# A change to a kernel

A Trainium2 kernel in Tile. Each change is traced through the code before it is run; then its result is given, and at the end why.

## The kernel

This version passes the check below. Parts that the changes do not touch are left out, as marked.

~~~python
import math
from contextlib import ExitStack
import concourse.bass as bass
import concourse.tile as tile
from concourse import mybir
from concourse.bass import ds
from concourse.masks import make_identity
from concourse._compat import with_exitstack
F32 = mybir.dt.float32
BF16 = mybir.dt.bfloat16
I32 = mybir.dt.int32
AF = mybir.ActivationFunctionType
# ... lines 13 to 16 left out
P = 128
KS = 19
NO_NODE = 1 << 20
MASKED = -1.0e30
FLOOR = -1.0e29
EPS = 1e-5
SLOPE = 0.2
# ... lines 24 to 32 stand in the diff
BITS = 6
OWN = 1024
def rows_bcast(src: bass.AP, n: int) -> bass.AP:
    return bass.AP(tensor=src.tensor, offset=src.offset, ap=[[0, P], [1, n]])
def node_ranges(n: int, mean: float) -> list[tuple[int, int]]:
    wander = math.sqrt(mean - 1.0) / mean**1.5
    out = []
    for k in range(n):
# ... lines 41 to 43 left out
        out.append((max(lo, 0) if k else 0, min(hi, P)))
    out[-1] = (out[-1][0], P if out[-1][1] > P // 2 else P // 2)
    return out
def general_path(
# ... lines 48 to 51 left out
    dst: bass.AP,
# ... lines 53 to 55 left out
    bias: bass.AP,
# ... lines 57 to 63 left out
):
    nc = tc.nc
    N, D = x.shape
    E = src.shape[0]
    L, R = w_rel.shape[0], w_rel.shape[1]
    KH = D // P
    NT = -(-N // P)
    BP = -(-E // (P * KS))
    EP = BP * KS
    NB = P * BP
    HX = D + 1
    groups = [list(range(g, min(g + 4, NT))) for g in range(0, NT, 4)]
    def rows(t: int) -> int:
        return min(P, N - t * P)
    consts = ctx.enter_context(tc.tile_pool(name="consts", bufs=1))
    dram = ctx.enter_context(tc.tile_pool(name="dram", bufs=1, space=DRAM))
# ... lines 80 to 85 left out
    eps = consts.tile([P, 1], F32)
    nc.vector.memset(eps, EPS)
    etab = dram.tile([NB + P, 3 * KS], I32)
    xr = dram.tile([N, R * D], F32)
# ... lines 90 to 92 left out
    first = consts.tile([1, NT], I32)
    span_i = consts.tile([1, 1], I32)
    with tc.tile_pool(name="prep", bufs=1) as prep, \
            tc.tile_pool(name="prep_ps", bufs=1, space=PSUM) as prep_ps:
# ... lines 97 to 131 left out
        for t_, base, step, n, mult in ((begins, 0, P, NT, 0), (ends, P, P, NT, 0),
                                        (up, 1, 1, BP, BP), (down, NB, -1, BP, -BP)):
# ... lines 134 to 164 left out
    def windows(body):
        nc.vector.tensor_copy(first, first0)
        with tc.For_i(0, span, P):
            with tc.tile_pool(name="ewp", bufs=4) as ewp:
                for t in range(NT):
                    at = nc.sync.value_load(first[0:1, t:t + 1], min_val=0, max_val=NB)
# ... lines 171 to 183 left out
    def load_x(pool, ts: list[int]):
        xt = pool.tile([P, 4, D], F32, name="xt")
# ... lines 186 to 194 left out
    def normalized(pool, xt: bass.AP, n: int):
        mv = pool.tile([P, 4, 2], F32, name="mv")
# ... lines 197 to 200 left out
        rstd = pool.tile([P, 4], F32, name="rstd")
# ... lines 202 to 215 left out
    with tc.tile_pool(name="weights", bufs=2) as wp:
        def load_weights(l: int):
# ... lines 218 to 223 left out
            bb = wp.tile([P, D], F32, name="bb")
            nc.sync.dma_start(bb, rows_bcast(bias[l], D))
            return wr, wo, bb
        def transform(pool, ps_pool, t: int, ht: bass.AP, weights):
            wr, wo, bb = weights
# ... lines 229 to 240 left out
            po = ps_pool.tile([P, D], F32, name="po", bufs=2)
# ... lines 242 to 245 left out
        with tc.tile_pool(name="tw", bufs=3) as tw, \
                tc.tile_pool(name="tps", bufs=2, space=PSUM) as tps:
            for ts in groups:
                xt = load_x(tw, ts)
# ... lines 250 to 252 left out
        for l in range(L):
            if l + 1 < L:
                weights = load_weights(l + 1)
            with tc.tile_pool(name="sw", bufs=2) as sw, \
                    tc.tile_pool(name="sps", bufs=2, space=PSUM) as sps:
# ... lines 258 to 270 left out
            if l + 1 < L:
                with tc.tile_pool(name="tw", bufs=3) as tw, \
                        tc.tile_pool(name="tps", bufs=2, space=PSUM) as tps:
# ... lines 274 to 281 left out
    for to, of in ((bv_s, bv), (wq_s, wq), (wk_s, wk)):
# ... lines 283 to 285 left out
    for to, of in ((bq_s, bq), (bk_s, bk)):
# ... lines 287 to 294 left out
    with tc.tile_pool(name="hw", bufs=3) as hw, \
            tc.tile_pool(name="hps", bufs=2, space=PSUM) as hps:
        for ts in groups:
            xt = load_x(hw, ts)
# ... lines 299 to 318 left out
    with tc.tile_pool(name="aw", bufs=2) as aw, \
            tc.tile_pool(name="aps", bufs=2, space=PSUM) as aps:
        chunks = [list(range(g, min(g + 4, KS))) for g in range(0, KS, 4)]
        def attend(t: int, ew, local):
# ... lines 323 to 352 left out
            po = aps.tile([P, D], F32, name="po")
            for js in chunks:
# ... lines 355 to 358 left out
                if js[0] % 8:
                    nc.scalar.copy(ex[:, :len(js), :], pe[:, :len(js), :])
                else:
                    nc.vector.tensor_copy(ex[:, :len(js), :], pe[:, :len(js), :])
                for i, j in enumerate(js):
                    nc.tensor.matmul(po, ex[:, i, :], rows_e[:, j, :D],
                                     start=(j == 0), stop=(j == KS - 1))
            v = val[:, t, :]
            nc.vector.scalar_tensor_tensor(v, v, corr, po, op0=ALU.mult, op1=ALU.add)
        windows(attend)
    nc.vector.tensor_scalar_max(s_n, s_n, 1e-30)
    nc.vector.reciprocal(s_n, s_n)
    for ts in groups:
        for t in ts:
            nc.vector.scalar_tensor_tensor(val[:, t, :], val[:, t, :], s_n[:, t:t + 1],
                                           acc[:, t, :], op0=ALU.mult, op1=ALU.add)
# ... lines 375 to 382 left out
def kernel_body(
# ... lines 384 to 387 left out
    dst: bass.AP,
# ... lines 389 to 391 left out
    bias: bass.AP,
# ... lines 393 to 399 left out
):
    nc = tc.nc
    N, D = x.shape
    E = src.shape[0]
    L, R = w_rel.shape[0], w_rel.shape[1]
# ... lines 405 to 412 stand in the diff
    NB = -(-NC // PB)
    NW = -(-(NC - LAST) // CW) + 1
    NLONG = NC - LAST - (NW - 1) * (CW - 1)
    NS = NW - 1 - NLONG
    runs = [(0, NLONG, 0, CW), (NLONG, NS, NLONG * CW, CW - 1), (NW - 1, 1, NC - LAST, LAST)]
    sizes = [k for _, n, _, k in runs for _ in range(n)]
    first_c = [sum(sizes[:t]) for t in range(NW)]
    ranges = {k: node_ranges(k, NC * P / N) for k in (CW, CW - 1, LAST)}
    spans = {k: ranges[k][-1][1] for k in ranges}
    SEG = R * P
    WMAX = R * max(b - a for n in ranges for a, b in ranges[n])
    groups = [list(range(g, min(g + 4, NT))) for g in range(0, NT, 4)]
    def rows(t: int) -> int:
        return min(P, N - t * P)
    keep = ctx.enter_context(tc.tile_pool(name="keep", bufs=1))
    dram = ctx.enter_context(tc.tile_pool(name="tables", bufs=1, space=DRAM))
# ... lines 429 to 433 left out
    eps = keep.tile([P, 1], F32)
    nc.vector.memset(eps, EPS)
    tab = [dram.tile([N + P, 3 * D], BF16, name=f"tab{i}") for i in range(L)]
    hx = dram.tile([N + P, HX], F32, name="hx")
    xa = dram.tile([N + P, D], F32, name="xa")
    src_t = keep.tile([P, NC], I32)
    seg = keep.tile([P, NC], F32)
    seg_p = keep.tile([P, NW], F32)
    loc = keep.tile([P, NC], F32)
    loc_p = keep.tile([P, NW], F32)
    own = keep.tile([P, NC], BF16)
    lane = keep.tile([P, 1], F32)
    base = keep.tile([1, NW], F32)
    base_i = keep.tile([1, NW], I32)
# ... lines 448 to 450 left out
    def by_window(a: bass.AP):
        return [(slice(w, w + n), a[:, c:c + n * k].rearrange("p (t k) -> p t k", k=k), k)
                for w, n, c, k in runs]
    def in_front(a: bass.AP):
        for w, n, c, k in runs:
            i = 0 if w else 1
            yield (slice(w + i, w + n), a[:, c - 1 + i * k:c + (n - 1) * k:k])
    first = ctx.enter_context(ExitStack())
    nw = first.enter_context(tc.tile_pool(name="nw", bufs=3))
    with tc.tile_pool(name="prep", bufs=1) as prep, \
            tc.tile_pool(name="prep_ps", bufs=1, space=PSUM) as prep_ps:
        WL = WIDE + 2
        LB = NG // GP
        def load_edges(name: str, a: bass.AP, front: int, fill: int, eng):
            s = prep.tile([PB, NB, WL], I32, name=name)
# ... lines 466 to 472 stand in the diff
                b = 0
# ... lines 474 to 495 stand in the diff
        col = prep.tile([PB, 8], F32)
        nc.gpsimd.iota(lane, pattern=[[0, 1]], base=0, channel_multiplier=1,
                       allow_small_or_imprecise_dtypes=True)
        place, t0 = col[:, 0:1], col[:, 1:2]
        nc.vector.tensor_copy(place, lane[:PB])
        for h in range(1, GP):
            nc.vector.tensor_scalar(t0, lane[:PB], h * GK - 0.5, -float(GK), op0=ALU.is_ge,
# ... lines 503 to 506 left out
        not_last = prep.tile([PB, 1], I32)
        nc.vector.tensor_scalar(not_last, place, GK - 1.5, -1.0, op0=ALU.is_le, op1=ALU.mult)
        is_last = col[:, 2:3]
        nc.vector.tensor_single_scalar(is_last, place, GK - 1.5, op=ALU.is_ge)
        off = col[:, 3:4]
        nc.vector.tensor_scalar(off, place, float(STEP - P), float(-LEAD - OWN), op0=ALU.mult,
                                op1=ALU.add)
        low = prep.tile([PB, NB], I32)
        nc.vector.tensor_scalar(low, first_d, off, None, op0=ALU.add)
        dif = prep.tile([PB, NB, WIDE + 1], I32)
        nc.vector.tensor_tensor(dif, dst_r[:, :, 1:], dst_r[:, :, :WIDE + 1], ALU.subtract)
        ahead = prep.tile([PB, NB, WIDE], I32)
        nc.vector.tensor_tensor(ahead, dst_r[:, :, :WIDE],
                                low.unsqueeze(2).to_broadcast([PB, NB, WIDE]), ALU.subtract)
        tag = prep.tile([PB, NB, WIDE], I32)
        nc.vector.scalar_tensor_tensor(tag, ahead, 8.0, typ_r[:, :, :WIDE], op0=ALU.mult,
                                       op1=ALU.add)
        nxt = prep.tile([PB, NB, WIDE], I32)
        nc.vector.scalar_tensor_tensor(nxt, typ_r[:, :, 1:WIDE + 1], 1.0, dif[:, :, 1:],
                                       op0=ALU.add, op1=ALU.mult)
        nc.vector.scalar_tensor_tensor(tag, nxt, 512.0, tag, op0=ALU.mult, op1=ALU.add)
        word = [prep.tile([PB, NB, WIDE], I32, name=f"word{i}") for i in range(2)]
        nc.vector.scalar_tensor_tensor(word[0], src_r[:, :, :WIDE], 14, tag,
                                       op0=ALU.logical_shift_left, op1=ALU.bitwise_or)
        some = prep.tile([PB, NB, WIDE], I32)
        nc.vector.tensor_scalar(some, dif[:, :, :WIDE], 0.0, -1.0, op0=ALU.is_equal,
# ... lines 533 to 539 stand in the diff
        nc.vector.tensor_scalar(some[:, LB, :], dst_r[:, LB, :WIDE], float(N), -1.0,
                                op0=ALU.is_lt, op1=ALU.mult)
        nc.vector.tensor_tensor(word[0][:, LB, :], word[0][:, LB, :], some[:, LB, :],
                                ALU.bitwise_and)
        with tc.tile_pool(name="moves", bufs=1, space=PSUM) as mps:
            n = WIDE
            for k in range(BITS):
                a, z = word[k % 2], word[(k + 1) % 2]
                m = mps.tile([PB, NB, WIDE + 1], I32, name="m")
# ... lines 549 to 556 left out
        done = word[BITS % 2][:, :, :P]
        parts_f = {}
        for name, shift, mask in (("src", 14, (1 << 13) - 1), ("at", 0, (OWN + 63) * 8),
                                  ("rel", 0, 7), ("own", 9, 15)):
            i_ = prep.tile([PB, NB, P], I32, name=f"{name}_i")
            nc.vector.tensor_scalar(i_, done, shift, mask, op0=ALU.logical_shift_right,
                                    op1=ALU.bitwise_and)
            f = prep.tile([PB, NB, P], F32, name=f"{name}_f")
            nc.scalar.copy(f, i_)
            parts_f[name] = f
        def turned(name: str):
            for b in range(0, NB, 4):
                pt = prep_ps.tile([P, 4 * PB], F32, name="turn", bufs=3)
                c0, c1 = b * PB, min((b + 4) * PB, NC)
                for i in range(b, min(b + 4, NB)):
# ... lines 572 to 574 left out
                yield pt[:, :c1 - c0], slice(c0, c1)
        for pt, cs in turned("src"):
            nc.vector.tensor_copy(src_t[:, cs], pt)
        low_f = prep.tile([PB, NB], F32)
        nc.vector.tensor_scalar_mul(low_f, low, float(R))
        diag = prep.tile([PB, NB, PB], F32)
        nc.vector.tensor_tensor(
            diag[:PB], ident[:PB, :PB].unsqueeze(1).to_broadcast([PB, NB, PB]),
            low_f[:PB].unsqueeze(2).to_broadcast([PB, NB, PB]), ALU.mult)
# ... lines 584 to 594 left out
        for pt, cs in turned("at"):
            nc.vector.tensor_tensor(dst_t[:, cs], pt, low_b[:, cs], ALU.add)
        for pt, cs in turned("rel"):
            nc.vector.tensor_tensor(seg_t[:, cs], pt, dst_t[:, cs], ALU.add)
        for pt, cs in turned("own"):
            nc.scalar.copy(own[:, cs], pt)
        front = prep.tile([1, NW], F32)
        nc.vector.memset(front[:, 0:1], -1.0)
        for at, view, k in by_window(dst_t):
            nc.vector.tensor_scalar_mul(base[:, at], view[0:1, :, 0], 1.0 / R)
        for at, view in in_front(dst_t):
            nc.vector.tensor_scalar_mul(front[:, at], view[0:1, :], 1.0 / R)
        nc.vector.tensor_copy(base_i, base)
        b_ps = prep_ps.tile([P, NW], F32)
        nc.tensor.matmul(b_ps, ones[0:1], base, start=True, stop=True)
        base_b = prep.tile([P, NW], F32)
        nc.vector.tensor_copy(base_b, b_ps)
        seg_b = prep.tile([P, NW], F32)
        nc.vector.tensor_scalar_mul(seg_b, b_ps, float(R))
# ... lines 614 to 616 left out
        for n in ranges:
# ... lines 618 to 620 left out
            for k, (lo, hi) in enumerate(ranges[n]):
                nc.gpsimd.memset(lows[n][:, k:k + 1], float(R * lo))
                nc.gpsimd.memset(lows_n[n][:, k:k + 1], float(lo))
                nc.gpsimd.memset(wides[n][:, k:k + 1], float(R * (hi - lo)))
        over = prep.tile([P, NC], F32)
        for (at, l_v, n), (_, d_v, _), (_, sg_v, _), (_, st_v, _), (_, o_v, _) in zip(
                by_window(loc), by_window(dst_t), by_window(seg), by_window(seg_t),
                by_window(over)):
            shape = [P, at.stop - at.start, n]
            nc.vector.scalar_tensor_tensor(
                l_v, d_v, 1.0 / R, base_b[:, at].unsqueeze(2).to_broadcast(shape),
                op0=ALU.mult, op1=ALU.subtract)
            nc.vector.tensor_tensor(sg_v, st_v, seg_b[:, at].unsqueeze(2).to_broadcast(shape),
                                    ALU.subtract)
            nc.vector.tensor_tensor(sg_v, sg_v, lows[n].unsqueeze(1).to_broadcast(shape),
                                    ALU.subtract)
            nc.vector.tensor_tensor(o_v, sg_v, wides[n].unsqueeze(1).to_broadcast(shape),
                                    ALU.subtract)
        nc.vector.memset(loc_p[:, 0:1], -1.0)
        nc.vector.memset(seg_p[:, 0:1], -1.0)
        for at, view in in_front(dst_t):
            nc.vector.scalar_tensor_tensor(loc_p[:, at], view, 1.0 / R, base_b[:, at],
                                           op0=ALU.mult, op1=ALU.subtract)
        for at, view in in_front(seg_t):
# ... lines 645 to 651 stand in the diff
            nc.vector.tensor_reduce(v, a, AX.X if len(a.shape) == 2 else AX.XY, ALU.max)
            nc.vector.tensor_scalar_add(v, v, -(most + 0.5))
        def at_least(a: bass.AP, least: float):
            v = next(vs)
# ... lines 656 to 677 stand in the diff
                nc.vector.tensor_scalar(t_[:rows_, bs], ahead[:rows_, bs, end], -1.0,
                                        float(OWN + end - (P - 1)), op0=ALU.mult, op1=ALU.add)
                nc.vector.tensor_scalar(t_[:rows_, bs], t_[:rows_, bs], is_last[:rows_], None,
                                        op0=ALU.mult)
                at_most(t_[:rows_, bs], 0.0)
        if REST:
            at_most(first_d[:, LB:LB + 1], float(N - (REST - KR * P)))
        row = prep.tile([1, NW], F32)
        nc.vector.tensor_sub(row, front, base)
        at_most(row, -1.0)
        row = prep.tile([1, NW], F32)
        nc.vector.tensor_sub(row[:, :NW - 1], base[:, 1:], base[:, :NW - 1])
        at_most(row[:, :NW - 1], float(P))
        at_most(base[:, 0:1], 0.0)
        at_most(base[:, NW - 2:NW - 1], float(N - P))
        at_most(base[:, NW - 1:NW], float(N - 1))
        at_least(base[:, NW - 1:NW], float(N - spans[LAST]))
        bad = prep.tile([P, 1], F32)
        nc.vector.tensor_reduce(bad, viol, AX.X, ALU.max)
# ... lines 697 to 699 left out
        nc.vector.tensor_reduce(bad_m, bad_ps[0:1, :], AX.X, ALU.max)
        bad_f = prep.tile([1, 1], F32)
        nc.vector.tensor_single_scalar(bad_f, bad_m, 0.0, op=ALU.is_ge)
        nc.vector.tensor_copy(bad_i, bad_f)
        lane_w = prep.tile([P, 1], F32)
        nc.vector.tensor_add(lane_w, lane, base_b[:, NW - 1:NW])
# ... lines 706 to 726 stand in the diff
    zero_f = nw.tile([P, HX], F32, bufs=1)
    nc.gpsimd.memset(zero_f, 0.0)
    nc.scalar.dma_start(hx[N:N + P, :], zero_f)
    for ts in groups:
        n = len(ts)
        xt = nw.tile([P, 4, D], F32, name="xt", bufs=6)
        whole = rows(ts[-1]) == P
        if whole:
            nc.sync.dma_start(
                xt[:, :n, :],
                x[ts[0] * P:(ts[-1] + 1) * P, :].rearrange("(t p) d -> p t d", p=P))
        else:
# ... lines 739 to 745 stand in the diff
        for i in range(n):
            nc.scalar.activation(xt[:, i, :], xt[:, i, :], AF.Relu, bias=shift[:, i:i + 1],
                                 scale=rstd[:, i:i + 1])
        hml = nw.tile([P, 4, 3, D], BF16, name="hml")
        nc.scalar.copy(hml[:, :n, 0, :], xt[:, :n, :])
        nc.vector.tensor_sub(xt[:, :n, :], xt[:, :n, :], hml[:, :n, 0, :])
        nc.scalar.copy(hml[:, :n, 1, :], xt[:, :n, :])
        nc.vector.tensor_sub(hml[:, :n, 2, :], xt[:, :n, :], hml[:, :n, 1, :])
        if whole:
            r0, r1 = ts[0] * P, (ts[-1] + 1) * P
            nc.sync.dma_start(tab[0][r0:r1, :].rearrange("(t p) w -> p t w", p=P),
                              hml[:, :n].rearrange("p t s d -> p t (s d)"))
        else:
            for i, t in enumerate(ts):
                nc.sync.dma_start(tab[0][t * P:t * P + rows(t), :],
                                  hml[:rows(t), i].rearrange("p s d -> p (s d)"))
    first.close()
    def ordered_path():
# ... lines 764 to 767 left out
        k_n = cst.tile([P, NW], F32)
        loops = cst.tile([P, NW, P], BF16)
        wv_s = cst.tile([P, KH, D], F32)
        bv_s = cst.tile([P, D], F32)
        bs = path.enter_context(tc.tile_pool(name="bs", bufs=3))
        def gather(to: bass.AP, table: bass.AP, index: bass.AP):
            nc.gpsimd.indirect_dma_start(
                out=to, out_offset=None, in_=table[:N, :],
                in_offset=bass.IndirectOffsetOnAxis(ap=index, axis=0))
        def at_base(t: int, after: bass.AP):
            first = bs.tile([1, 1], I32, name="first")
            nc.vector.scalar_tensor_tensor(first, after[0:1, 0:1], 0.0, base[:, t:t + 1],
                                           op0=ALU.mult, op1=ALU.add)
            return nc.sync.value_load(first[0:1, 0:1], min_val=0,
                                      max_val=N - P if t < NW - 1 else N - 1)
        with ExitStack() as s:
            s.enter_context(tc.manual_schedule())
            wp = s.enter_context(tc.tile_pool(name="weights", bufs=1))
            mp = s.enter_context(tc.tile_pool(name="msgs", bufs=26))
            raw = s.enter_context(tc.tile_pool(name="raw", bufs=1))
            op = s.enter_context(tc.tile_pool(name="hots", bufs=2))
            xp = s.enter_context(tc.tile_pool(name="owns", bufs=1))
            ap_ = s.enter_context(tc.tile_pool(name="aggs", bufs=2))
            rp = s.enter_context(tc.tile_pool(name="rows", bufs=1))
            one = s.enter_context(tc.tile_pool(name="ones", bufs=1))
# ... lines 793 to 799 stand in the diff
                              one.tile([P, 1], F32, name=f"b{name}"),
                              one.tile([P, D], F32, name=f"u{name}"),
                              one.tile([P, 1], F32, name=f"c{name}")])
            ones_p = one.tile([P, P], F32)
            nc.vector.memset(ones_p, 1.0)
            ident_b = one.tile([P, P], BF16)
            nc.vector.tensor_copy(ident_b, ident)
            def load_weights(l: int):
                wr = wp.tile([P, KH, R, D], F32, name="wr")
# ... lines 809 to 813 left out
                bb = wp.tile([P, D], F32, name="bb")
                nc.scalar.dma_start(bb, rows_bcast(bias[l], D))
                return wr, wo, bb
            def load_head():
                nc.scalar.dma_start(wv_s, wv.rearrange("(k p) e -> p k e", p=P))
                nc.scalar.dma_start(bv_s, rows_bcast(bv, D))
                for (w, b, _, _), w_of, b_of in zip(heads, (wq, wk), (bq, bk)):
                    nc.scalar.dma_start(w, rows_bcast(w_of, D))
                    nc.scalar.dma_start(b, rows_bcast(b_of, 1))
            def turn_heads():
                for w, b, u, c in heads:
                    scr = rp.tile([P, D], F32, name="scr")
                    col = rp.tile([P, KH], F32, name="col")
                    diag = rp.tile([P, KH, P], F32, name="x_t", bufs=2)
                    pt = ops.tile([P, KH, P], F32, name="pt")
                    for h in range(KH):
                        nc.vector.scalar_tensor_tensor(
                            scr, wv_s[:, h, :], 1.0, w, op0=ALU.mult, op1=ALU.mult,
                            accum_out=col[:, h:h + 1])
# ... lines 833 to 836 left out
                    nc.scalar.copy(u, pt.rearrange("p h f -> p (h f)"))
                    nc.vector.scalar_tensor_tensor(scr, bv_s, 1.0, w, op0=ALU.mult, op1=ALU.mult,
                                                   accum_out=c)
                    nc.vector.tensor_add(c, c, b)
            raw_k = [n // 2 for n in sizes]
            raws = []
            for t in range(NW):
                c = first_c[t] + raw_k[t]
# ... lines 845 to 852 stand in the diff
                nc.scalar.activation(msg[:, 0, :], v, AF.Relu)
                yield
                nc.vector.scalar_tensor_tensor(v, v, 0.0, msg[:, 0, :], op0=ALU.max,
                                               op1=ALU.subtract)
                nc.scalar.copy(msg[:, 1, :], v)
                yield
                nc.vector.tensor_sub(msg[:, 2, :], v, msg[:, 1, :])
                yield
            def count_loops(t: int):
                n = sizes[t]
                c0 = first_c[t]
                width = max(hi - lo for lo, hi in ranges[n])
                rel = op.tile([P, CW], F32, name="rel")
                nc.vector.tensor_sub(rel[:, :n], loc[:, c0:c0 + n], lows_n[n])
                hot = op.tile([P, CW, WMAX // R], BF16, name="hot_n")
                nc.vector.tensor_tensor(
                    hot[:, :n, :width], up[:, :width].unsqueeze(1).to_broadcast([P, n, width]),
                    rel[:, :n].unsqueeze(2).to_broadcast([P, n, width]), ALU.is_equal)
                yield
                pl = ops.tile([P, P], F32, name="pl")
                for k, (lo, hi) in enumerate(ranges[n]):
                    nc.tensor.matmul(pl[:, lo:hi], own[:, c0 + k:c0 + k + 1].to_broadcast([P, P]),
                                     hot[:, k, :hi - lo], start=(k == 0), stop=(k == n - 1),
                                     skip_group_check=True)
                    if k % 2:
                        yield
                nc.scalar.copy(loops[:, t, :spans[n]], pl[:, :spans[n]])
                yield
            def own_rows(t: int, xt: bass.AP):
                m = spans[sizes[t]]
                x_t = rp.tile([P, KH, P], F32, name="x_t", bufs=2)
                by = xp.tile([P, KH, R, P], F32, name="by")
                pt = ops.tile([P, KH, P], F32, name="pt")
                for k in range(KH):
                    for i in range(3):
                        nc.tensor.matmul(pt[:, k, :m], xt[:m, i, k * P:(k + 1) * P],
                                         ident_b[:m, :m], start=(k == 0 and i == 0),
                                         stop=(k == KH - 1 and i == 2), skip_group_check=True)
                nc.scalar.copy(x_t[:, :, :m], pt[:, :, :m])
                yield x_t, by
                for r in range(R):
                    nc.vector.scalar_tensor_tensor(
                        by[:, :, r, :m], loops[:, t, :m].unsqueeze(1).to_broadcast([P, KH, m]),
                        float(r + 1), x_t[:, :, :m], op0=ALU.is_equal, op1=ALU.mult)
                    if r % 2:
                        yield x_t, by
            def evacuate(banks, half: int, ag: bass.AP, by: bass.AP):
                for h in range(KH):
                    ns = slice(half * (P // 2), (half + 1) * (P // 2))
                    nc.vector.tensor_tensor(
                        ag[:, h, :, ns], banks[half][h].rearrange("p (n r) -> p r n", r=R),
                        by[:, h, :, ns], ALU.add)
            def finish(l: int, at, x_t: bass.AP, x0, ag: bass.AP, weights, t: int):
# ... lines 906 to 916 stand in the diff
                for i in range(parts):
                    upto = len(todo) * (i + 1) // parts
                    for r, h in todo[done:upto]:
                        if r < R:
                            nc.tensor.matmul(po[:m], ag[:, h, r, :m], wr[:, h, r, :],
                                             start=(r == 0 and h == 0), stop=False,
                                             skip_group_check=True)
                        else:
                            nc.tensor.matmul(po[:m], x_t[:, h, :m], wo[:, h, :], start=False,
# ... lines 926 to 951 stand in the diff
                for c, (_, _, u, off) in enumerate(heads):
                    nc.vector.scalar_tensor_tensor(scr[:m], row[:m, :D], 1.0, u[:m], op0=ALU.mult,
                                                   op1=ALU.mult, accum_out=qk[:m, c:c + 1])
                    to = k_n[:m, t:t + 1] if c else row[:m, D:HX]
# ... lines 956 to 962 stand in the diff
            for l in range(L):
                weights = load_weights(l)
                if l == L - 1:
                    load_head()
                hots: list[tuple[bass.AP, bass.AP | None]] = []
                def make_hots():
                    i = len(hots)
                    t, k = order[i]
                    n = min(2, sizes[t] - k)
                    hot_p = None
                    if k == 0 and t > 0:
                        hot_p = op.tile([P, R], BF16, name="hot_p", bufs=3)
                        nc.vector.tensor_scalar(hot_p, up[:, :R], seg_p[:, t:t + 1], None,
                                                op0=ALU.is_equal)
                    width = R * max(hi - lo for lo, hi in ranges[sizes[t]][k:k + n])
                    pair = op.tile([P, 2, WMAX], BF16, name="hots", bufs=5)
                    nc.vector.tensor_tensor(
                        pair[:, :n, :width], up[:, :width].unsqueeze(1).to_broadcast([P, n, width]),
                        seg[:, i:i + n].unsqueeze(2).to_broadcast([P, n, width]), ALU.is_equal)
                    for j in range(n):
                        hots.append((pair[:, j, :], hot_p if j == 0 else None))
                while len(hots) < AHEAD:
# ... lines 985 to 1006 stand in the diff
                        begun = [False, False]
                        ag = ap_.tile([P, KH, R, P], F32, name="ag")
                    for b in halves:
                        if banks[b] is None:
                            banks[b] = [gps.tile([P, SEG // 2], F32, name="bank")
                                        for _ in range(KH)]
                    def add(msg, hot, lo: int, hi: int):
                        cuts = [(max(lo, b * SEG // 2), min(hi, (b + 1) * SEG // 2), b)
                                for b in range(2)]
                        cuts = [c for c in cuts if c[0] < c[1]]
                        for h in range(KH):
                            for s_ in range(3):
                                w = msg[:, s_, h * P:(h + 1) * P]
                                for a, z, b in cuts:
                                    nc.tensor.matmul(
                                        banks[b][h][:, a - b * SEG // 2:z - b * SEG // 2], w,
                                        hot[:, a - lo:z - lo],
                                        start=(not begun[b] and s_ == 0), stop=False,
# ... lines 1025 to 1036 stand in the diff
                        msg = mp.tile([P, 3, D], BF16, name="msg")
                        gather(msg.rearrange("p s d -> p (s d)"), tab[l], src_t[:, i:i + 1])
                    if len(hots) < min(i + AHEAD, len(order)):
                        make_hots()
                    hot, hot_p = hots[i]
                    if hot_p is not None:
# ... lines 1043 to 1064 stand in the diff
        with ExitStack() as s:
            mp = s.enter_context(tc.tile_pool(name="heads", bufs=48))
            ep = s.enter_context(tc.tile_pool(name="edges", bufs=6))
            cp = s.enter_context(tc.tile_pool(name="logits", bufs=2))
            rp = s.enter_context(tc.tile_pool(name="rows2", bufs=2))
            aps = s.enter_context(tc.tile_pool(name="aps", bufs=1, space=PSUM))
            NE = CW + 2
            ahead = None
            for t in range(NW):
                n, m = sizes[t], spans[sizes[t]]
                refs = [] if ahead is None else [(ahead, loc_p[:, t:t + 1])]
                for k in range(n):
# ... lines 1077 to 1079 left out
                    refs.append((msg, loc[:, c:c + 1]))
                ahead = refs[-1][0]
                mine = rp.tile([P, HX], F32, name="mine")
                refs.append((mine, lane))
                chunks = [list(range(g, min(g + 4, len(refs)))) for g in range(0, len(refs), 4)]
                sm = rp.tile([P, 8], F32, name="sm")
# ... lines 1086 to 1089 left out
                tops = rp.tile([P, 4], F32, name="tops")
                for g, js in enumerate(chunks):
                    pq = aps.tile([P, 4, P], F32, name="pq", bufs=3)
                    for i, j in enumerate(js):
                        other = ep.tile([P, P], F32, name="other")
                        nc.vector.tensor_scalar(other[:, :m], up[:, :m], refs[j][1], None,
                                                op0=ALU.not_equal)
                        if j == 0:
                            at = at_base(t, other)
                            xt = rp.tile([P, D], F32, name="xt")
                            nc.sync.dma_start(xt[:m], xa[ds(at, m), :])
                            nc.vector.tensor_add(xt[:m], xt[:m], bv_s[:m])
                            nc.sync.dma_start(mine, hx[ds(at, P), :])
                        qm = ep.tile([P, P], F32, name="qm")
                        nc.scalar.activation(qm[:, :m], other[:, :m], AF.Identity, scale=MASKED,
                                             bias=refs[j][0][:, D:HX])
# ... lines 1106 to 1108 left out
                    nc.scalar.activation(to, flat, AF.Identity, scale=SLOPE, bias=k2)
                    nc.vector.tensor_reduce(tops[:m, g:g + 1], flat, AX.X, ALU.max)
                    nc.vector.scalar_tensor_tensor(to, flat, k1, to, op0=ALU.add, op1=ALU.max)
# ... lines 1112 to 1114 left out
                nc.vector.tensor_scalar(m2, top, SLOPE, k2, op0=ALU.mult, op1=ALU.add)
# ... lines 1116 to 1138 left out
                po = aps.tile([P, D], F32, name="po")
# ... lines 1140 to 1163 left out
def kernel(**inputs):
# ... lines 1165 to 1171 left out
    for name in _INS:
# ... lines 1173 to 1176 left out
        args.append(nc.dram_tensor(f"in_{name}_dram", a.shape, _mybir.dt.from_np(a.dtype),
# ... lines 1178 to 1184 left out
~~~

## The check

Each version is built for the chip and then run in the instruction-level simulator with its race detector on. The run must end, and the outputs must be finite and agree with the reference within bounds. A version can fail by a data race, a semaphore race, a deadlock, NaN or inf, wrong values, a read of memory that it has not written, or a refusal by the build. The simulator fills memory that was never written with NaN and refuses most reads of bytes that still belong to an earlier tile. Tile gives a tile its slot at its first write; tiles of one tag take their slots in the order in which the code first writes them, while other ready work may be reordered; a deadlock over slots is found when the kernel is built.

## Change 1, to the kernel above

~~~diff
--- before.py
+++ after.py
@@ -24,9 +24,9 @@
 CW = 14
 LAST = 5
 SPREAD = 4.25
-GR = 36
-GK = 34
-GP = 3
+GE = 4336
+GK = 32
+GP = 4
 STEP = 135
 LEAD = 4
 WIDE = 191
@@ -405,8 +405,8 @@
     KH = D // P
     HX = D + 1
     NT = -(-N // P)
-    NG = E // (GR * P)
-    REST = E - NG * GR * P
+    NG = E // GE
+    REST = E - NG * GE
     KR = -(-math.ceil(REST * (1 - N / E) + 4) // P) if REST else 0
     NC = NG * GK + KR
     PB = GP * GK
@@ -466,7 +466,7 @@
             nc.vector.memset(s[:, 0, :LEAD], front)
             nc.vector.memset(s[:, LB, :], fill)
             def load(to: bass.AP, g: int, i: int, dims):
-                at = a.offset + g * GR * P + i * STEP - LEAD
+                at = a.offset + g * GE + i * STEP - LEAD
                 eng.dma_start(to, bass.AP(tensor=a.tensor, offset=at, ap=dims))
             for h in range(GP):
                 nb = (NG - h + GP - 1) // GP
@@ -474,22 +474,25 @@
                 if h == 0:
                     eng.dma_start(s[0:1, 0, LEAD:], bass.AP(
                         tensor=a.tensor, offset=a.offset, ap=[[0, 1], [1, WL - LEAD]]))
-                    load(s[1:GK, 0, :], 0, 1, [[STEP, GK - 1], [1, WL]])
+                    for i, j in ((1, GK // 2), (GK // 2, GK)):
+                        load(s[i:j, 0, :], 0, i, [[STEP, j - i], [1, WL]])
                     b = 1
                 load(s[h * GK:(h + 1) * GK, b:nb, :], b * GP + h, 0,
-                     [[STEP, GK], [GP * GR * P, nb - b], [1, WL]])
-            for i in range(KR):
-                p = NG % GP * GK + i
+                     [[STEP, GK], [GP * GE, nb - b], [1, WL]])
+            p = NG % GP * GK
+            whole = min(KR, (REST + LEAD - WL) // STEP + 1)
+            load(s[p:p + whole, LB, :], NG, 0, [[STEP, whole], [1, WL]])
+            for i in range(whole, KR):
                 n = min(WL, REST - i * STEP + LEAD)
-                load(s[p:p + 1, LB, :n], NG, i, [[0, 1], [1, n]])
+                load(s[p + i:p + i + 1, LB, :n], NG, i, [[0, 1], [1, n]])
             return s
         first_d = prep.tile([PB, NB], I32)
         nc.vector.memset(first_d, 0)
         for h in range(GP):
             nb = (NG + (1 if REST else 0) - h + GP - 1) // GP
             nc.sync.dma_start(first_d[h * GK:(h + 1) * GK, :nb], bass.AP(
-                tensor=dst.tensor, offset=dst.offset + h * GR * P,
-                ap=[[0, GK], [GP * GR * P, nb], [1, 1]]))
+                tensor=dst.tensor, offset=dst.offset + h * GE,
+                ap=[[0, GK], [GP * GE, nb], [1, 1]]))
         dst_r = load_edges("dst_r", dst, -1, N, nc.sync)
         typ_r = load_edges("typ_r", edge_type, 0, 0, nc.scalar)
         src_r = load_edges("src_r", src, -1, N, nc.scalar)
@@ -533,7 +536,7 @@
                                 op1=ALU.mult)
         nc.vector.tensor_tensor(word[0], word[0], some, ALU.bitwise_and)
         for part, m in ((slice(0, LEAD), not_first),
-                        (slice(GR * P - (GK - 1) * STEP + LEAD, WIDE), not_last)):
+                        (slice(GE - (GK - 1) * STEP + LEAD, WIDE), not_last)):
             w_ = word[0][:, :, part]
             nc.vector.tensor_tensor(w_, w_, m.unsqueeze(2).to_broadcast(
                 [PB, NB, part.stop - part.start]), ALU.bitwise_and)
@@ -645,7 +648,9 @@
             nc.vector.tensor_tensor(seg_p[:, at], view, seg_b[:, at], ALU.subtract)
         viol = prep.tile([P, 20], F32)
         nc.vector.memset(viol, -1.0)
-        vs = iter(range(20))
+        counts = viol[:PB, 17:20]
+        vs = iter(range(17))
+        ns = iter(range(3))
         def at_most(a: bass.AP, most: float):
             v = next(vs)
             v = viol[:a.shape[0], v:v + 1]
@@ -656,22 +661,26 @@
             v = viol[:a.shape[0], v:v + 1]
             nc.vector.tensor_reduce(v, a, AX.X if len(a.shape) == 2 else AX.XY, ALU.min)
             nc.vector.tensor_scalar(v, v, -1.0, least - 0.5, op0=ALU.mult, op1=ALU.add)
+        def count_of():
+            i = next(ns)
+            return counts[:, i:i + 1]
         at_most(over, -1.0)
         scr = prep.tile([P, NC], F32)
         nc.vector.scalar_tensor_tensor(scr, seg, float(-4 * OWN), seg, op0=ALU.is_gt, op1=ALU.mult)
         at_least(scr, 0.0)
         wide = prep.tile([PB, NB, WIDE], F32)
-        at_least(dif[:PB], 0.0)
-        nc.vector.tensor_tensor(wide[:PB], src_r[:PB, :, :WIDE], dst_r[:PB, :, :WIDE],
-                                ALU.is_equal)
-        nc.vector.tensor_tensor(wide[:PB], dif[:PB, :, :WIDE], wide[:PB], ALU.subtract)
-        at_most(wide[:PB], 0.0)
-        nc.vector.tensor_tensor(wide[:PB], dif[:PB, :, :WIDE], dif[:PB, :, 1:], ALU.add)
-        at_most(wide[:PB], 1.0)
+        least = prep.tile([PB, NB, WIDE + 1], F32)
+        nc.scalar.activation(least, dif, AF.Relu, scale=-1.0, accum_out=count_of())
+        nc.vector.tensor_tensor(wide, src_r[:, :, :WIDE], dst_r[:, :, :WIDE], ALU.not_equal)
+        nc.vector.scalar_tensor_tensor(wide, wide, 1.0, dif[:, :, :WIDE], op0=ALU.mult,
+                                       op1=ALU.mult, accum_out=count_of())
+        nc.vector.scalar_tensor_tensor(wide, dif[:, :, :WIDE], 1.0, dif[:, :, 1:], op0=ALU.mult,
+                                       op1=ALU.mult, accum_out=count_of())
+        nc.vector.tensor_scalar_add(counts, counts, -0.5)
         for rows_, bs in ((PB, slice(0, LB)), (NG % GP * GK + KR, slice(LB, LB + 1))):
             at_least(ahead[:rows_, bs, 0], float(OWN))
             at_most(ahead[:rows_, bs, WIDE - 1], float(OWN + (1 << BITS) - 1))
-        end = GR * P - 1 - (GK - 1) * STEP + LEAD
+        end = GE - 1 - (GK - 1) * STEP + LEAD
         for rows_, bs in ((PB, slice(0, LB)), (NG % GP * GK, slice(LB, LB + 1))):
             if rows_:
                 t_ = prep.tile([PB, NB], F32, name="t_", bufs=2)
@@ -706,21 +715,15 @@
         nc.vector.tensor_copy(last_i, lane_w)
         nc.vector.tensor_scalar_min(lane_w, lane_w, float(N - 1))
         nc.vector.tensor_copy(last_c, lane_w)
-    def split(hml: bass.AP, v: bass.AP, work: bass.AP, first: str):
-        nc.scalar.activation(hml[:, 0, :], v, AF.Relu if first == "relu" else AF.Copy)
-        nc.vector.scalar_tensor_tensor(work, v, 0.0, hml[:, 0, :], op0=ALU.max, op1=ALU.subtract)
-        nc.scalar.copy(hml[:, 1, :], work)
-        nc.vector.tensor_sub(hml[:, 2, :], work, hml[:, 1, :])
-    def statistics(pool, xt: bass.AP, n: int, m: int = P):
+    def moments(pool, xt: bass.AP, n: int, m: int = P):
         mv = pool.tile([P, 4, 2], F32, name="mv")
         for i in range(n):
             st = pool.tile([P, 6], F32, name="st")
             nc.vector.bn_stats(st[:m], xt[:m, i, :])
             nc.vector.bn_aggr(mv[:m, i, :], st[:m])
-        rstd = pool.tile([P, 4], F32, name="rstd")
-        nc.scalar.activation(rstd[:m, :n], mv[:m, :n, 1], AF.Sqrt, bias=eps[:m])
-        nc.vector.reciprocal(rstd[:m, :n], rstd[:m, :n])
-        return mv, rstd
+        std = pool.tile([P, 4], F32, name="std")
+        nc.scalar.activation(std[:m, :n], mv[:m, :n, 1], AF.Sqrt, bias=eps[:m])
+        return mv, std
     zero = nw.tile([P, 3 * D], BF16, bufs=1)
     nc.gpsimd.memset(zero, 0.0)
     nc.scalar.dma_start(tab[0][N:N + P, :], zero)
@@ -739,7 +742,8 @@
             nc.vector.memset(xt[:, n - 1, :], 0.0)
             for i, t in enumerate(ts):
                 nc.sync.dma_start(xt[:rows(t), i, :], x[t * P:t * P + rows(t), :])
-        mv, rstd = statistics(nw, xt, n)
+        mv, rstd = moments(nw, xt, n)
+        nc.vector.reciprocal(rstd[:, :n], rstd[:, :n])
         shift = nw.tile([P, 4], F32, name="shift")
         nc.vector.scalar_tensor_tensor(shift[:, :n], mv[:, :n, 0], -1.0, rstd[:, :n],
                                        op0=ALU.mult, op1=ALU.mult)
@@ -793,7 +797,8 @@
             gps = s.enter_context(tc.tile_pool(name="gps", bufs=4, space=PSUM))
             ops = s.enter_context(tc.tile_pool(name="ops", bufs=1, space=PSUM))
             AHEAD = 5
-            STEPS = CW - 1
+            FROM, UPTO = 2, CW - 3
+            STEPS = UPTO + 3
             heads = []
             for name in ("q", "k"):
                 heads.append([one.tile([P, D], F32, name=f"w{name}"),
@@ -845,8 +850,10 @@
                 raws.append(raw.tile([P, 1, D], F32, name=f"raw{t}"))
                 gather(raws[t][:, 0, :], x, src_t[:, c:c + 1])
             def norm_split(msg: bass.AP, xr: bass.AP):
-                mv, rstd = statistics(rp, xr, 1)
+                mv, std = moments(rp, xr, 1)
                 yield
+                nc.vector.reciprocal(std[:, :1], std[:, :1])
+                rstd = std
                 v = xr[:, 0, :]
                 nc.vector.tensor_scalar(v, v, mv[:, 0, 0:1], rstd[:, 0:1], op0=ALU.subtract,
                                         op1=ALU.mult)
@@ -906,11 +913,12 @@
                 wr, wo, bb = weights
                 m = spans[sizes[t]]
                 last = l + 1 == L
-                yield
-                parts = STEPS - (4 if last else 2)
                 if last and x0 is None:
                     x0 = rp.tile([P, D], F32, name="x0")
                     nc.sync.dma_start(x0, x[ds(at, P), :])
+                for _ in range(FROM):
+                    yield
+                parts = UPTO - FROM
                 todo = [(r, h) for r in range(R) for h in range(KH)] + [(R, h) for h in range(KH)]
                 po = ops.tile([P, D], F32, name="po")
                 done = 0
@@ -926,26 +934,33 @@
                                              stop=(h == KH - 1), skip_group_check=True)
                     done = upto
                     yield
-                nc.vector.tensor_add(po[:m], po[:m], bb[:m])
+                v = rp.tile([P, D], F32, name="v")
+                nc.vector.tensor_add(v[:m], po[:m], bb[:m])
                 if not last:
                     hml = rp.tile([P, 3, D], BF16, name="hml")
-                    split(hml[:m], po[:m], po[:m], "relu")
+                    nc.scalar.activation(hml[:m, 0, :], v[:m], AF.Relu)
+                    yield
+                    nc.vector.scalar_tensor_tensor(v[:m], v[:m], 0.0, hml[:m, 0, :], op0=ALU.max,
+                                                   op1=ALU.subtract)
+                    nc.scalar.copy(hml[:m, 1, :], v[:m])
+                    yield
+                    nc.vector.tensor_sub(hml[:m, 2, :], v[:m], hml[:m, 1, :])
                     nc.sync.dma_start(tab[l + 1][ds(at, m), :],
                                       hml[:m].rearrange("p s d -> p (s d)"))
-                    yield
                     return
                 x1 = rp.tile([P, 1, D], F32, name="x1")
-                nc.vector.scalar_tensor_tensor(x1[:m, 0, :], po[:m], 0.0, x0[:m], op0=ALU.max,
+                nc.vector.scalar_tensor_tensor(x1[:m, 0, :], v[:m], 0.0, x0[:m], op0=ALU.max,
                                                op1=ALU.add)
+                mv, rstd = moments(rp, x1, 1, m)
+                nc.sync.dma_start(xa[ds(at, m), :], x1[:m, 0, :])
                 yield
-                mv, rstd = statistics(rp, x1, 1, m)
+                nc.vector.reciprocal(rstd[:m, :1], rstd[:m, :1])
                 shift = rp.tile([P, 1], F32, name="shift")
                 nc.vector.scalar_tensor_tensor(shift[:m], mv[:m, 0, 0:1], -1.0, rstd[:m, 0:1],
                                                op0=ALU.mult, op1=ALU.mult)
                 row = rp.tile([P, HX], F32, name="row")
                 nc.scalar.activation(row[:m, :D], x1[:m, 0, :], AF.Relu, bias=shift[:m],
                                      scale=rstd[:m, 0:1])
-                nc.sync.dma_start(xa[ds(at, m), :], x1[:m, 0, :])
                 yield
                 scr = rp.tile([P, D], F32, name="scr")
                 qk = rp.tile([P, 2], F32, name="qk")
@@ -956,7 +971,6 @@
                     nc.vector.tensor_add(to, qk[:m, c:c + 1], off[:m])
                     if c == 0:
                         nc.sync.dma_start(hx[ds(at, m), :], row[:m])
-                yield
             order = [(t, k) for t in range(NW) for k in range(sizes[t])]
             for _ in count_loops(0):
                 pass
@@ -985,22 +999,29 @@
                     make_hots()
                 ahead = None
                 unfinished = []
-                banks = begun = ag = at = x0 = x_t = by = rows_of = counts = None
+                to_copy = []
+                banks = begun = ag = x0 = x_t = by = rows_of = counts = None
+                own_of = {}
+                def load_own(t: int):
+                    at = nc.sync.value_load(base_i[0:1, t:t + 1], min_val=0,
+                                            max_val=N - P if t < NW - 1 else N - 1)
+                    m = spans[sizes[t]]
+                    xt = rp.tile([P, 3, D], BF16, name="xt", bufs=2)
+                    nc.sync.dma_start(xt[:m].rearrange("p s d -> p (s d)"),
+                                      tab[l][ds(at, m), :])
+                    own_of[t] = (at, xt)
+                load_own(0)
                 for i, (t, k) in enumerate(order):
                     n = sizes[t]
+                    final = t == NW - 1
                     lo, hi = ranges[n][k]
                     halves = [b for b in range(2) if R * lo < (b + 1) * SEG // 2
                               and R * hi > b * SEG // 2]
                     if k == 0:
-                        at = nc.sync.value_load(base_i[0:1, t:t + 1], min_val=0,
-                                                max_val=N - P if t < NW - 1 else N - 1)
-                        m = spans[n]
-                        xt = rp.tile([P, 3, D], BF16, name="xt")
-                        nc.sync.dma_start(xt[:m].rearrange("p s d -> p (s d)"),
-                                          tab[l][ds(at, m), :])
+                        at, xt = own_of.pop(t)
                         rows_of = own_rows(t, xt)
-                        counts = count_loops(t + 1) if l == 0 and t < NW - 1 else iter(())
-                        if l == L - 1 and t == NW - 1:
+                        counts = count_loops(t + 1) if l == 0 and not final else iter(())
+                        if l == L - 1 and final:
                             x0 = one.tile([P, D], F32, name="x0_last")
                             gather(x0, x, last_c)
                         banks = [None, None]
@@ -1025,12 +1046,6 @@
                                         skip_group_check=True)
                         for _, _, b in cuts:
                             begun[b] = True
-                    if l == 0 and k == 0:
-                        raw_m = op.tile([P, 3, D], BF16, name="raw_m", bufs=2)
-                        made = norm_split(raw_m, raws[t])
-                    if l == 0:
-                        for _ in range(-(-4 // raw_k[t])):
-                            next(made, None)
                     if l == 0 and k == raw_k[t]:
                         msg = raw_m
                     else:
@@ -1043,22 +1058,35 @@
                         add(ahead, hot_p, 0, R)
                     add(msg, hot, R * lo, R * hi)
                     ahead = msg
-                    final = t == NW - 1
-                    for _ in range(2 if final and k else k >= 3):
+                    for c in to_copy:
+                        evacuate(*c)
+                    to_copy = []
+                    if 0 in halves and (k == n - 1 or R * ranges[n][k + 1][0] >= SEG // 2):
+                        to_copy.append((banks, 0, ag, by))
+                    if k == n - 1 and banks[1] is not None:
+                        to_copy.append((banks, 1, ag, by))
+                    if l == 0:
+                        if k == 0:
+                            raw_m = op.tile([P, 3, D], BF16, name="raw_m", bufs=2)
+                            made = norm_split(raw_m, raws[t])
+                        for _ in range(-(-4 // raw_k[t]) if k >= raw_k[t] - 4 else 0):
+                            next(made, None)
+                        if k:
+                            next(counts, None)
+                    for _ in range(0 if k == 0 else 2 if final else k == 1 or k >= 3):
                         x_t, by = next(rows_of, (x_t, by))
-                    if 0 in halves and (k == n - 1 or R * ranges[n][k + 1][0] >= SEG // 2):
-                        evacuate(banks, 0, ag, by)
-                    if k == n - 1 and banks[1] is not None:
-                        evacuate(banks, 1, ag, by)
-                    if l == 0:
-                        next(counts, None)
+                    if k == CW // 2 and not final:
+                        load_own(t + 1)
                     for _ in range(-(-STEPS // (n - 1)) if final else 1):
-                        while unfinished and next(unfinished[0], "done") == "done":
-                            unfinished.pop(0)
+                        for f in list(unfinished):
+                            if next(f, "done") == "done":
+                                unfinished.remove(f)
                     if l == L - 1 and i == CW // 2:
                         turn_heads()
                     if k == n - 1:
                         unfinished.append(finish(l, at, x_t, x0, ag, weights, t))
+                for c in to_copy:
+                    evacuate(*c)
                 for f in unfinished:
                     for _ in f:
                         pass
~~~

### Trace

1. Hunks in order.
- Constants: GR becomes GE=4336; GK 34 to 32, GP 3 to 4, so PB=128.
- NG, REST and the load offsets use GE.
- `load_edges`: block 0 split into two DMAs; whole tail rows merged into one DMA; `first_d` strides.
- `not_last` slice start.
- `viol`: 17 check columns plus three `counts` columns filled by `accum_out`; new tile `least`; `end`.
- `split` removed; `statistics` becomes `moments`, reciprocal moved to the callers.
- FROM=2, UPTO=11, STEPS=14.
- `norm_split`: reciprocal after the first yield.
- `finish`: new SBUF tile "v", new yields, x0 load first, xa store earlier.
- `load_own` prefetch, tag "xt" bufs=2.
- Main loop: `evacuate` deferred by `to_copy`; `made`, `counts`, `rows_of` steps moved; all unfinished generators advance together.

2. Geometry. Old group: 4608 edges, 34 columns. New: 4336 edges, 32 columns. Slice start was 4608-33·135+4=157 and is now 4336-31·135+4=155, below WIDE=191; `end`=154. The last row reads up to 31·135-4+193=4374, 38 edges into the next group, which exists while REST≥38. Tail: `whole` rows end at (whole-1)·135-4+193 ≤ REST by the formula, so they stay in bounds. `whole` ≤ 0 would need REST<189. The inputs are left out, so REST is not formed. Row starts h·32 now fall on quadrant boundaries. The lines that make `not_first` are left out.

3. Check columns. Printed calls to at_most/at_least: over 1, scr 1, ahead 4, t_ at most 2, REST 1, final six: 15. That fits `range(17)`. Previously 18 of 20.

4. Counts. `viol` is memset to -1, then three instructions write `accum_out` to columns 17..19 on 128 partitions, then -0.5 is added. For sorted input each sum is 0: Relu(-dif) is 0, and the dif products vanish where the old checks held (dif ≤ equal flag; neighbouring difs sum ≤ 1). The result is -0.5, below the `is_ge 0` test. In tail rows, fill is N for src and dst; the step to N is a dif followed by zero difs. The old stricter checks had the same step, and their max form would be tripped by it sooner than the product form. If a count trips, `bad_i` is raised; its use is left out. `least` is F32 in SBUF, input I32 in SBUF, as `nc.scalar.copy(f, i_)` already reads.

5. `norm_split` steps. It has four yields; `msg[:, 2, :]` is written on the fourth next. n=14: raw_k=7, one step at k=3,4,5,6, done before the use at k=7. n=13: raw_k=6, k=2..5. n=5: raw_k=2, two steps at k=0 and k=1. All complete in time. raw_m with bufs=2 is last read in its own window or as `ahead`, only if k=n-1, which raw_k never is.

6. `own_rows` steps. Yields: one after x_t, then one per odd r. Lines `8.0` and mask 7 give R=8: five steps, and SEG//2=512 floats, one bank. Non-final windows step at k=1,3,4,5,6, one earlier than before (k=3..7). The first evacuation is queued when ranges[k+1][0] ≥ 64 and traced one trip later. The low bound passes 64 only after mid-window, k≥6, so evacuation is traced at k≥7, after `by` is complete. Is the tuple's `by` stale? It is captured before that trip's step, but from k=2 on it names this window's tile. Final window: steps at k=1 (2), k=2 (2), k=3 (1). Capture at k=4 if the span is 64; a capture at k≥2 otherwise holds the right tile, and the lines setting lo are left out.

7. Deferred evacuation and PSUM "bank" slots (bufs=4; KH tiles per half, two with KH=2). At k=0 of window t+1, `banks = [None, None]` rebinds, so the tuple keeps the old list. New half-0 banks take the slots of window t's half 0, evacuated mid-window. Window t's half 1 is evacuated after `add` at k=0. If both halves were pending at k=n-1, four slots would be held, but the evacuation runs on VectorE and needs nothing from the new matmuls. At the final window the pending copy is window NW-2's half 1, likewise. `ag` bufs=2: the new ag is first written mid-window, after finish(t-1)... its slot belongs to window t-1, whose finish ended earlier.

8. `by` (bufs=1): the new tile is first written at k=3, after the old evacuation at k=0. In the final window it is written at k=1, also after. `loops[:, t+1]`: count_loops needs 1+n//2+1 ≤ 9 steps; k=1..12 gives 12. Window NW-2 feeds the final window's n=5 count: four steps.

9. `finish` steps. Yields: 2+9, then two more, then a final next that runs the tail: 14 = STEPS. Its first next is at k=0 of the next window, after the evacuation in that trip, and matmuls start at k=2. With n=14 it ends at k=13. With n=13 it has 13 steps and ends at k=0 of the following window, beside the next finish. `list(unfinished)` runs the older first; its tail (hml[2], store, or scr/qk/row) is traced before the newer one's x0 load. x0's last read was at step 12. x_t (bufs=2): finish(t) reads it through k=10 of t+1; x_t(t+2) comes at k=1 of t+2. Final window: 4 steps per trip, 20 in all, enough. turn_heads takes an "x_t" slot at i=7, window 0, with only one x_t live; the next x_t takes the slot pattern diag, then x_t(1) after x_t(0).

10. Following that: order of "x_t" writes in layer L-1 is x_t(0) at k=1, diag q, diag k at i=7, x_t(1). x_t(0) is held until finish(0). diag q takes the free slot, releases it, diag k reuses it, x_t(1) reuses it. Slots come from a free pool, so no cycle; before, x_t(0) at k=3 preceded i=7 too. The previous layer's last x_t was drained.

11. Tags shared between `norm_split` and `finish`: mv, st, std (bufs=1) are used by norm_split only for l=0 and by finish only when last; with L above 1 they do not overlap. "v" is released at the tail of finish, before the next v at step 12.

12. DRAM order. Windows overlap in `tab[l+1][ds(at, m)]`, xa, hx; stores remain in window order on one tile, which Tile tracks. `load_own(0)` for layer l follows the drain of layer l-1. `load_own(t+1)` reads tab[l] while stores go to tab[l+1]. xt bufs=2 holds windows t and t+1. Extra space is about 2.5 KiB; the total cannot be formed.

13. No certain fault is found. The riskiest new accesses are `evacuate` reading `by` and old banks one trip late, closed by the k≥3 steps and the rebinding `banks = [None, None]`, and the regrouped geometry, whose input sizes are unseen. The forecast is a pass.

Verdict before the run: it passes the check (chance of passing: 66 in 100).

### Result

The version passed the check.

## Why change 1 passed

A near version read memory that it had not written, or went out of bounds:

~~~text
RuntimeError: Attempt to read data for sbuf tensor raw_m_16825 (id: 2114) accessed memory that's potentially conflicting with
  - raw_m_16295 (line 1070, id: 2050)
~~~

From that version to this one:

~~~diff
--- before.py
+++ after.py
@@ -1070,5 +1070,5 @@
                             raw_m = op.tile([P, 3, D], BF16, name="raw_m", bufs=2)
                             made = norm_split(raw_m, raws[t])
-                        if k >= raw_k[t] - 4:
+                        for _ in range(-(-4 // raw_k[t]) if k >= raw_k[t] - 4 else 0):
                             next(made, None)
                         if k:
~~~

The tightest place is `norm_split`, now stepped after the use in each trip. It has four yields: after `moments`, after `msg[:, 0, :]`, after `msg[:, 1, :]` and after `msg[:, 2, :]`. So four `next(made, None)` calls must be traced before `msg = raw_m` at `k == raw_k[t]`, because `add` reads `msg[:, s_, ...]` for all three `s_`. This rule comes from the code.

Windows of 14 and 13 have raw_k 7 and 6, and one step at each of k=3..6 or k=2..5 gives four. The last window has `LAST = 5` and raw_k 2, so only k=0 and k=1 precede the use. There `range(-(-4 // raw_k[t]) ...)` gives two steps per trip, four in all.

The near version's `if k >= raw_k[t] - 4:` took one step per trip. That is the same for the long windows, but gives only two steps in the last window, so only `msg[:, 0, :]` is written by k=2. The read of parts 1 and 2 by the matmuls in `add`, the only printed readers of those parts at k=2, found bytes of an earlier tile of the same bufs=2 tag. The message matches: `raw_m_16825` against `raw_m_16295`. On a chip those reads would likely return stale values from an earlier window (not run). The simulator pass settles nothing about the chip.

The trace in hindsight. Step 5 decided it: its counts (k=3..6, k=2..5, two steps at k=0 and k=1 for n=5) hold, and cover the line the near version lacked, though step 13 ranked `evacuate` as riskier.

Step 11 is false in "released at the tail of finish": in the last layer `v` is last read at step 12, by the `x1` instruction. This is harmless.

Steps resting on unprinted values: 2 (REST, `not_first`), 4 (use of `bad_i`), 6 ("k≥6", from `node_ranges`), 7 (KH=2), 11 (it needs only L above 1), 12 (2.5 KiB needs D=256 and omits `least`). The pass settles tail bounds and evacuation timing for these inputs in the simulator, and space and slot cycles at the build.

To carry over. When a change moves the `next()` calls that drive a generator filling a tile, count the yields before its last write, plus one, against the steps traced before the first read, for every window size, the shortest above all.
